# Start-up and tail of a hand-synchronised conditional MLP: on-chip broadcast of the row constants, condition registers loaded one batch ahead, and a reordered last layer for the final batch

A Trainium2 kernel in raw Bass, reviewed for correctness before it was run.

## The reference

~~~python
import numpy as np
import jax
import jax.numpy as jnp
def _softmax(x, axis=-1):
    return jax.nn.softmax(x, axis=axis)
def _gelu(x):
    return jax.nn.gelu(x, approximate=True)
def _silu(x):
    return jax.nn.silu(x)
def _sigmoid(x):
    return jax.nn.sigmoid(x)
def _layernorm(x, axis=-1, eps=1e-05):
    m = jnp.mean(x, axis=axis, keepdims=True)
    v = jnp.var(x, axis=axis, keepdims=True)
    return (x - m) / jnp.sqrt(v + eps)
def _scatter_add(tgt, idx, src, axis=0):
    return tgt.at[idx].add(src)
def _segment_sum(src, seg, n):
    return jax.ops.segment_sum(src, seg, n)
kernel_name = 'mk_cond_seq_d1_seqx_r2_a484a7'
def setup_inputs(seed: int=0):
    np.random.seed(seed)
    _w = jnp.asarray
    def _rec_inputs():
        import jax
        import jax.numpy as jnp
        _rk = jax.random.key(seed)
        x = -7.109e-05 + 0.9999 * jax.random.normal(jax.random.fold_in(_rk, 1), (16, 512, 512), jnp.float32)
        _lenS = 512 - jax.random.randint(jax.random.fold_in(_rk, 7), (16,), 0, max(1, 512 // 4) + 1, jnp.int32)
        _lenS2 = 512 - jax.random.randint(jax.random.fold_in(_rk, 8), (16,), 0, max(1, 512 // 4) + 1, jnp.int32)
        itok_B_0_2 = jax.random.randint(jax.random.fold_in(_rk, 11), (16,), 0, 3, jnp.int32)
        return (x, itok_B_0_2)
    x, itok_B_0_2 = _rec_inputs()
    def _L0_cond_setup():
        import jax, jax.numpy as jnp
        import numpy as np
        H = 512
        EPS = 1e-05
        def _gelu(x):
            return jax.nn.gelu(x, approximate=False)
        key = jax.random.key(seed)
        ks = jax.random.split(key, 16)
        s = 1.0 / np.sqrt(H)
        inp = {'x': jax.random.normal(ks[0], (64, 512, H), dtype=jnp.float32), 'condition': jax.random.randint(ks[1], (64,), 0, 3), 'w1_nr': jax.random.normal(ks[2], (H, H), dtype=jnp.float32) * s, 'b1_nr': jnp.zeros((H,), dtype=jnp.float32), 'w2_nr': jax.random.normal(ks[3], (H, H), dtype=jnp.float32) * s, 'b2_nr': jnp.zeros((H,), dtype=jnp.float32), 'w1_tsr': jax.random.normal(ks[4], (H, H), dtype=jnp.float32) * s, 'b1_tsr': jnp.zeros((H,), dtype=jnp.float32), 'w2_tsr': jax.random.normal(ks[5], (H, H), dtype=jnp.float32) * s, 'b2_tsr': jnp.zeros((H,), dtype=jnp.float32), 'w1_sr': jax.random.normal(ks[6], (H, 2 * H), dtype=jnp.float32) * s, 'b1_sr': jnp.zeros((2 * H,), dtype=jnp.float32), 'w2_sr': jax.random.normal(ks[7], (2 * H, H), dtype=jnp.float32) * (1.0 / np.sqrt(2 * H)), 'b2_sr': jnp.zeros((H,), dtype=jnp.float32), 'w3_sr': jax.random.normal(ks[8], (H, H), dtype=jnp.float32) * s, 'b3_sr': jnp.zeros((H,), dtype=jnp.float32), 'gamma': jnp.ones((H,), dtype=jnp.float32), 'beta': jnp.zeros((H,), dtype=jnp.float32)}
        return inp
    _L0_cond_all = _L0_cond_setup()
    _L0_cond_in = {k: v for k, v in _L0_cond_all.items() if k in ('w1_nr', 'b1_nr', 'w2_nr', 'b2_nr', 'w1_tsr', 'b1_tsr', 'w2_tsr', 'b2_tsr', 'w1_sr', 'b1_sr', 'w2_sr', 'b2_sr', 'w3_sr', 'b3_sr', 'gamma', 'beta')}
    del _L0_cond_all
    return {'x': x, 'itok_B_0_2': itok_B_0_2, 'L0_cond_w1_nr': _L0_cond_in['w1_nr'], 'L0_cond_b1_nr': _L0_cond_in['b1_nr'], 'L0_cond_w2_nr': _L0_cond_in['w2_nr'], 'L0_cond_b2_nr': _L0_cond_in['b2_nr'], 'L0_cond_w1_tsr': _L0_cond_in['w1_tsr'], 'L0_cond_b1_tsr': _L0_cond_in['b1_tsr'], 'L0_cond_w2_tsr': _L0_cond_in['w2_tsr'], 'L0_cond_b2_tsr': _L0_cond_in['b2_tsr'], 'L0_cond_w1_sr': _L0_cond_in['w1_sr'], 'L0_cond_b1_sr': _L0_cond_in['b1_sr'], 'L0_cond_w2_sr': _L0_cond_in['w2_sr'], 'L0_cond_b2_sr': _L0_cond_in['b2_sr'], 'L0_cond_w3_sr': _L0_cond_in['w3_sr'], 'L0_cond_b3_sr': _L0_cond_in['b3_sr'], 'L0_cond_gamma': _L0_cond_in['gamma'], 'L0_cond_beta': _L0_cond_in['beta']}
def reference(x, itok_B_0_2, L0_cond_w1_nr, L0_cond_b1_nr, L0_cond_w2_nr, L0_cond_b2_nr, L0_cond_w1_tsr, L0_cond_b1_tsr, L0_cond_w2_tsr, L0_cond_b2_tsr, L0_cond_w1_sr, L0_cond_b1_sr, L0_cond_w2_sr, L0_cond_b2_sr, L0_cond_w3_sr, L0_cond_b3_sr, L0_cond_gamma, L0_cond_beta):
    import jax
    import jax.numpy as jnp
    def _L0_cond_ref(x, condition, w1_nr, b1_nr, w2_nr, b2_nr, w1_tsr, b1_tsr, w2_tsr, b2_tsr, w1_sr, b1_sr, w2_sr, b2_sr, w3_sr, b3_sr, gamma, beta):
        import jax, jax.numpy as jnp
        import numpy as np
        H = 512
        EPS = 1e-05
        def _gelu(x):
            return jax.nn.gelu(x, approximate=False)
        out_nr = _gelu(jnp.einsum('bth,hk->btk', x, w1_nr) + b1_nr)
        out_nr = jnp.einsum('bth,hk->btk', out_nr, w2_nr) + b2_nr
        out_tsr = _gelu(jnp.einsum('bth,hk->btk', x, w1_tsr) + b1_tsr)
        out_tsr = jnp.einsum('bth,hk->btk', out_tsr, w2_tsr) + b2_tsr
        h = _gelu(jnp.einsum('bth,hk->btk', x, w1_sr) + b1_sr)
        h = _gelu(jnp.einsum('bth,hk->btk', h, w2_sr) + b2_sr)
        out_sr = jnp.einsum('bth,hk->btk', h, w3_sr) + b3_sr
        c = condition[:, None, None]
        out = jnp.where(c == 0, out_nr, jnp.where(c == 1, out_tsr, jnp.where(c == 2, out_sr, jnp.zeros_like(x))))
        y = x + out
        mu = jnp.mean(y, axis=-1, keepdims=True)
        var = jnp.mean((y - mu) ** 2, axis=-1, keepdims=True)
        return (y - mu) * jax.lax.rsqrt(var + EPS) * gamma + beta
    x = _L0_cond_ref(x, itok_B_0_2, L0_cond_w1_nr, L0_cond_b1_nr, L0_cond_w2_nr, L0_cond_b2_nr, L0_cond_w1_tsr, L0_cond_b1_tsr, L0_cond_w2_tsr, L0_cond_b2_tsr, L0_cond_w1_sr, L0_cond_b1_sr, L0_cond_w2_sr, L0_cond_b2_sr, L0_cond_w3_sr, L0_cond_b3_sr, L0_cond_gamma, L0_cond_beta)
    return x
_drawn_inputs = setup_inputs
def setup_inputs(seed=0):
    import zlib
    import numpy as np
    out = dict(_drawn_inputs(seed))
    spreads = {'L0_cond_b1_nr': (0.0, 0.1),
     'L0_cond_b2_nr': (0.0, 0.1),
     'L0_cond_b1_tsr': (0.0, 0.332),
     'L0_cond_b2_tsr': (0.0, 0.1),
     'L0_cond_b1_sr': (0.0, 0.319),
     'L0_cond_b2_sr': (0.0, 0.1),
     'L0_cond_b3_sr': (0.0, 0.1),
     'L0_cond_gamma': (1.0, 0.2),
     'L0_cond_beta': (0.0, 0.1)}
    factors = {}
    for name, (base, spread) in spreads.items():
        noise = np.random.default_rng([zlib.crc32(name.encode()), seed]).standard_normal(out[name].shape)
        drawn = base * np.exp(spread * noise) if base else spread * noise
        out[name] = jnp.asarray(drawn.astype(out[name].dtype))
    for name, factor in factors.items():
        out[name] = (out[name] * factor).astype(out[name].dtype)
    return out
~~~

## The kernel before

This version passed the check below.

~~~python
from contextlib import ExitStack
import concourse.bass as bass
from concourse import mybir
P = 128
NBATCH = 16
T = 512
H = 512
HC = H // P
TT = T // P
EPS = 1e-5
NR, TSR, SR, NONE = 0, 1, 2, 3
W1, W2, W3 = {NR: 0, SR: 8, TSR: 28}, {NR: 4, SR: 16, TSR: 32}, {SR: 24}
N_WCHUNK = 36
B1, B2 = {NR: 0, TSR: 4, SR: 8}, {SR: 16}
N_BCOL = 20
R_GAMMA, R_BETA, N_ROW = 3, 4, 5
PAIRS = {"nr": 0, "sr": 4, "tsr": 14}
EARLY = [("x0", 0), ("nr", 0), ("x0", 1), ("nr", 1), ("nr", 2), ("nr", 3),
         ("sr", 0), ("sr", 1), ("sr", 2), ("sr", 3)]
EARLY_SLOTS = [0, 1, 2, 3, 4, 0, 1, 2, 3, 4]
N_PROLOGUE = 6
SR_REST = [("sr", n) for n in range(4, 10)]
X1, TSR_ALL = [("x1", 0), ("x1", 1)], [("tsr", n) for n in range(4)]
def late_loads(kind):
    if kind == NR:
        return list(zip(X1 + SR_REST + TSR_ALL, [0, 1] + [2, 0, 1, 2, 0, 1] + [2, 0, 1, 2]))
    return list(zip(SR_REST + TSR_ALL + X1, [2, 0, 1, 2, 0, 1] + [2, 0, 1, 2] + [0, 1]))
def late_splits(kind):
    rest = EARLY[N_PROLOGUE:]
    if kind == NR:
        return rest[:1], [rest[1:3], rest[3:], [], []], SR_REST[4:]
    return rest + SR_REST, [[]] * 8, []
def conditional_mlp(nc, x, x_t, cond, weights, bias_cols, rows, out):
    fp32, fp32r, i32 = mybir.dt.float32, mybir.dt.float32r, mybir.dt.int32
    ALU, ACT = mybir.AluOpType, mybir.ActivationFunctionType
    ctx = ExitStack()
    with ctx:
        def sb(name, shape, dt=fp32):
            return ctx.enter_context(nc.sbuf_tensor(name, shape, dt))
        def sem(name):
            return ctx.enter_context(nc.semaphore(name))
        w_hi = sb("w_hi", [P, N_WCHUNK, H], fp32r)
        w_lo = sb("w_lo", [P, N_WCHUNK, H], fp32r)
        stage = sb("stage", [P, 3, 2, T])
        x_hi = sb("x_hi", [P, HC, T], fp32r)
        x_lo = sb("x_lo", [P, HC, T], fp32r)
        g_hi = sb("g_hi", [P, 4, T], fp32r)
        g_lo = sb("g_lo", [P, 4, T], fp32r)
        y = sb("y", [P, TT, H])
        row = sb("row", [P, N_ROW, H])
        bcol = sb("bcol", [P, N_BCOL])
        cond_sb = sb("cond_sb", [1, NBATCH], i32)
        bn = sb("bn", [P, TT, 6])
        mv = sb("mv", [P, TT, 2])
        var_eps = sb("var_eps", [P, TT])
        rstd = sb("rstd", [P, TT])
        power = sb("power", [P, TT])
        bank = [ctx.enter_context(nc.psum_tensor(f"bank{i}", [P, 512], fp32)) for i in range(8)]
        g_hi32 = g_hi[:, :, :].bitcast(fp32)
        x_hi32 = x_hi[:, :, :].bitcast(fp32)
        w_hi32 = w_hi[:, :, :].bitcast(fp32)
        s_const = sem("s_const")
        s_cond = sem("s_cond")
        s_bias = sem("s_bias")
        s_affine = sem("s_affine")
        s_power = sem("s_power")
        s_full = [sem(f"s_full{i}") for i in range(5)]
        s_tsr = [sem(f"s_tsr{i}") for i in range(4)]
        s_hi = sem("s_hi")
        s_split = {g: sem(f"s_split_{g}") for g in ("x0", "x1", "nr", "sr", "tsr")}
        s_xs = sem("s_xs")
        s_stage = sem("s_stage")
        s_h = sem("s_h")
        s_g = sem("s_g")
        s_gs = sem("s_gs")
        s_y = sem("s_y")
        s_acc = sem("s_acc")
        s_row = [sem(f"s_row{t}") for t in range(TT)]
        s_xb = sem("s_xb")
        s_ev = sem("s_ev")
        s_bn = sem("s_bn")
        s_mv = sem("s_mv")
        s_var = sem("s_var")
        s_own = sem("s_own")
        s_rstd = sem("s_rstd")
        s_rstd_end = sem("s_rstd_end")
        s_v = sem("s_v")
        s_v_end = sem("s_v_end")
        s_n = sem("s_n")
        s_fin = sem("s_fin")
        s_out = [sem(f"s_out{t}") for t in range(TT)]
        def take(eng, s, n=1):
            eng.wait_ge(s, n)
            eng.sem_inc(s, -n)
        def dispatch(eng, b, body):
            c = eng.value_load(cond_sb[0:1, bass.ds(b, 1)])
            with eng.If(c == NR):
                body(NR)
            with eng.Else():
                with eng.If(c == SR):
                    body(SR)
                with eng.Else():
                    with eng.If(c == TSR):
                        body(TSR)
                    with eng.Else():
                        body(NONE)
        def over_batches(eng, step):
            step(0, True, False)
            with eng.Fori(1, NBATCH - 1) as b:
                step(b, False, False)
            step(NBATCH - 1, False, True)
        def slot(s):
            return stage[:, s, :, :] if s < 3 else y[:, 2 * (s - 3):2 * (s - 3) + 2, :]
        def n_hidden(kind):
            return {NR: 4, TSR: 4, SR: 8, NONE: 0}[kind]
        def hidden_bank(kind, j):
            if kind != SR:
                return j
            return (3, 2)[j] if j < 2 else 4 + (j - 2) % 4
        def operand(item):
            group, n = item
            if group in PAIRS:
                n += PAIRS[group]
            c = slice(2 * n, 2 * n + 2)
            if group in PAIRS:
                return w_hi[:, c, :], w_lo[:, c, :], w_hi32[:, c, :]
            return x_hi[:, c, :], x_lo[:, c, :], x_hi32[:, c, :]
        def slot_of(kind):
            return {**dict(zip(EARLY, EARLY_SLOTS)), **dict(late_loads(kind))}
        block = ctx.enter_context(nc.Block())
        @block.sync
        def _(eng):
            x_rows = x.rearrange("b (p c) h -> b p c h", c=TT)
            out_rows = out.rearrange("b (p c) h -> b p c h", c=TT)
            x_halves = x_t.rearrange("b f p n -> (b f) p n")
            eng.dma_start(cond_sb[:, :], cond.rearrange("(a b) -> a b", a=1)).then_inc(s_cond, 16)
            def load_slot(s, src, full=None):
                eng.dma_start(slot(s), src.rearrange("p (c n) -> p c n", c=2)).then_inc(full or s_full[s], 16)
            def tile_of(dram, b, t):
                return dram[bass.ds(b, 1), :, t, :].rearrange("a p h -> p (a h)")
            def store(b, t):
                take(eng, s_fin)
                eng.dma_start(tile_of(out_rows, b, t), y[:, t, :]).then_inc(s_out[t], 16)
            def load_row(b, t):
                eng.dma_start(y[:, t, :], tile_of(x_rows, b, t)).then_inc(s_row[t], 16)
            def load_item(item, s, former):
                group, n = item
                if former:
                    eng.wait_ge(s_split[former[0]], former[1] + 1)
                load_slot(s, weights[PAIRS[group] + n] if group in PAIRS else x_halves[n + (2 if group == "x1" else 0)],
                          s_tsr[n] if group == "tsr" else None)
            def load_broadcast(first, end, s):
                eng.dma_start(row[:, first:end, :], rows.rearrange("(a r) h -> a r h", a=1)[:, first:end, :].to_broadcast(
                    [P, end - first, H])).then_inc(s, 16)
            in_slot = {}
            for i, (item, s) in enumerate(zip(EARLY, EARLY_SLOTS)):
                load_item(item, s, in_slot.get(s))
                in_slot[s] = item
                if i == 2:
                    eng.dma_start(bcol[:, :], bias_cols).then_inc(s_const, 16)
            def body(kind):
                held = dict(in_slot)
                for i, (item, s) in enumerate(late_loads(kind)):
                    if i == 2:
                        load_broadcast(0, R_GAMMA, s_bias)
                        for t in range(TT):
                            if t % 2 == 0:
                                y_item = in_slot[3 + t // 2]
                                eng.wait_ge(s_split[y_item[0]], y_item[1] + 1)
                            load_row(0, t)
                    if i == 4:
                        load_broadcast(R_GAMMA, N_ROW, s_affine)
                    load_item(item, s, held[s])
                    held[s] = item
                for f in range(2):
                    eng.wait_ge(s_split[held[f][0]], held[f][1] + 1)
            dispatch(eng, 0, body)
            def step(b, last=False):
                if not last:
                    for f in range(2):
                        take(eng, s_stage)
                        load_slot(f, x_halves[bass.ds(b * 2 + (2 + f), 1), :, :].rearrange("a p n -> p (a n)"))
                def reload(t):
                    take(eng, s_out[t], 16)
                    load_row(b, t)
                for t in range(TT):
                    store(b - 1, t)
                    if t >= 2:
                        reload(t - 2)
                reload(2)
                reload(3)
            with eng.Fori(1, NBATCH - 1) as b:
                step(b)
            step(NBATCH - 1, True)
            for t in range(TT):
                store(NBATCH - 1, t)
            for t in range(TT):
                take(eng, s_out[t], 16)
        @block.tensor
        def _(eng):
            def product(dst, a_hi, a_lo, b_hi, b_lo, first, final):
                eng.matmul(dst, a_hi, b_hi, start=first, stop=False)
                eng.matmul(dst, a_hi, b_lo, start=False, stop=False)
                return eng.matmul(dst, a_lo, b_hi, start=False, stop=final)
            def layer1(kind, j, staged=False):
                dst, n = bank[hidden_bank(kind, j)][:, :], bass.ts(j % HC, P)
                wide = 2 if kind == SR else 1
                for c in range(HC):
                    if staged and c % 2 == 0:
                        eng.wait_ge(s_split["x0"], c // 2 + 1)
                        eng.wait_ge(s_split["nr"], c // 2 + 1)
                    w = W1[kind] + wide * c + j // HC
                    last = product(dst, w_hi[:, w, n], w_lo[:, w, n], x_hi[:, c, :], x_lo[:, c, :], c == 0, c == HC - 1)
                last.then_inc(s_h, 1)
            def layer2_sr(j, i):
                w, n = W2[SR] + j, bass.ts(i, P)
                return product(bank[i][:, :], w_hi[:, w, n], w_lo[:, w, n], g_hi[:, j % 4, :], g_lo[:, j % 4, :], j == 0, j == 7)
            def last_layer(w, claim):
                def add(j, t):
                    n = bass.ts(t, P)
                    return product(bank[4 + t][:, :], g_hi[:, j, n], g_lo[:, j, n], w_hi[:, w + j, :], w_lo[:, w + j, :], j == 0, j == HC - 1)
                for j in range(2):
                    take(eng, s_gs)
                    for t in range(TT):
                        if claim and j == 0:
                            take(eng, s_acc)
                        add(j, t)
                take(eng, s_gs, 2)
                for t in range(TT):
                    add(2, t)
                    add(3, t).then_inc(s_y, 1)
            def step(b, first, last):
                def body(kind):
                    if not first:
                        for f in range(2):
                            take(eng, s_xs)
                            eng.sem_inc(s_stage, 1)
                    if kind == NONE:
                        return
                    if kind == SR:
                        eng.wait_ge(s_split["sr"], 4)
                    if kind == TSR:
                        eng.wait_ge(s_split["tsr"], 4)
                    if first and kind != NR:
                        eng.wait_ge(s_split["x0"], 2)
                    if kind != SR:
                        for j in range(HC):
                            layer1(kind, j, staged=first and kind == NR and j == 0)
                        if kind == NR:
                            eng.wait_ge(s_split["nr"], 4)
                        last_layer(W2[kind], claim=True)
                        return
                    for j in range(4):
                        if j == 2:
                            take(eng, s_acc, 4)
                        layer1(kind, j)
                    eng.wait_ge(s_split["sr"], 8)
                    for j in range(6):
                        if j != 1:
                            take(eng, s_gs)
                        for i in range(HC):
                            if j == 0 and i == 2:
                                take(eng, s_gs)
                            layer2_sr(j, i)
                        if j + 4 < 8:
                            layer1(kind, j + 4)
                    take(eng, s_gs, 2)
                    for i in range(HC):
                        layer2_sr(6, i)
                        layer2_sr(7, i).then_inc(s_h, 1)
                    eng.wait_ge(s_split["sr"], 10)
                    last_layer(W3[SR], claim=False)
                dispatch(eng, b, body)
            eng.wait_ge(s_cond, 16)
            eng.sem_inc(s_acc, 4)
            over_batches(eng, step)
        @block.scalar
        def _(eng):
            def hi_slot(s, dst):
                take(eng, s_full[s], 16)
                eng.copy(dst, slot(s)).then_inc(s_hi, 1)
            def split_item(item, s):
                hi_slot(s, operand(item)[0])
            def gelu(psum, slot, col, landed=1):
                if landed:
                    take(eng, s_h, landed)
                b = bcol[:, col:col + 1]
                eng.activation(g_hi[:, slot, :], psum, ACT.Gelu, bias=b)
                eng.activation(psum, psum, ACT.Gelu, bias=b).then_inc(s_g, 1)
            def step(b, first, last):
                def body(kind):
                    before, behind, final = late_splits(kind) if first else ([], [[]] * 8, [])
                    slots = slot_of(kind)
                    for item in before:
                        split_item(item, slots[item])
                    for j in range(n_hidden(kind)):
                        gelu(bank[hidden_bank(kind, j)][:, :], j % 4, B1[kind] + j)
                        for item in behind[j]:
                            split_item(item, slots[item])
                    if first:
                        for item in X1:
                            split_item(item, slots[item])
                        for item in SR_REST[:4] if kind == NR else []:
                            split_item(item, slots[item])
                    elif not last:
                        for f in range(2):
                            hi_slot(f, x_hi[:, 2 * f:2 * f + 2, :])
                    if kind == SR:
                        for i in range(HC):
                            gelu(bank[i][:, :], i, B2[SR] + i, (1, 1, 2, 0)[i])
                    if last:
                        return
                    for t in range(TT):
                        take(eng, s_v)
                        take(eng, s_rstd)
                        eng.activation(y[:, t, :], y[:, t, :], ACT.Copy, scale=rstd[:, t:t + 1]).then_inc(s_n, 1)
                    for item in final:
                        split_item(item, slots[item])
                dispatch(eng, b, body)
            for item, s in zip(EARLY[:N_PROLOGUE], EARLY_SLOTS):
                split_item(item, s)
            eng.wait_ge(s_const, 16)
            eng.wait_ge(s_cond, 16)
            over_batches(eng, step)
        @block.vector
        def _(eng):
            def lo_slot(s, lo, hi32):
                take(eng, s_hi)
                return eng.tensor_tensor(lo, slot(s), hi32, ALU.subtract)
            def split_item(item, s):
                _, lo, hi32 = operand(item)
                lo_slot(s, lo, hi32).then_inc(s_split[item[0]], 1)
            def lo_chunk(psum, slot):
                take(eng, s_g)
                eng.tensor_tensor(g_lo[:, slot, :], psum, g_hi32[:, slot, :], ALU.subtract).then_inc(s_gs, 1)
            def residual(kind, t):
                take(eng, s_xb)
                if kind != NONE:
                    take(eng, s_y)
                    eng.tensor_tensor(y[:, t, :], bank[4 + t][:, :], y[:, t, :], ALU.add).then_inc(s_ev, 1)
            def stats(kind, t):
                if kind != NONE:
                    take(eng, s_ev)
                    eng.sem_inc(s_acc, 1)
                eng.bn_stats(bn[:, t, :], y[:, t, :]).then_inc(s_bn, 1)
            def moments(kind, t):
                take(eng, s_bn)
                eng.bn_aggr(mv[:, t, :], bn[:, t, :]).then_inc(s_mv, 1)
            def centre(kind, t, done):
                take(eng, s_mv)
                eng.sem_inc(s_var, 1)
                eng.scalar_tensor_tensor(out=y[:, t, :], in0=y[:, t, :], scalar=mv[:, t, 0:1], in1=row[:, R_GAMMA, :],
                                         op0=ALU.subtract, op1=ALU.mult).then_inc(done, 1)
            def finish(t):
                take(eng, s_v_end)
                take(eng, s_rstd_end)
                eng.scalar_tensor_tensor(out=y[:, t, :], in0=y[:, t, :], scalar=rstd[:, t:t + 1], in1=row[:, R_BETA, :],
                                         op0=ALU.mult, op1=ALU.add).then_inc(s_fin, 1)
            def step(b, first, last):
                def body(kind):
                    before, behind, final = late_splits(kind) if first else ([], [[]] * 8, [])
                    slots = slot_of(kind)
                    for item in before:
                        split_item(item, slots[item])
                    for j in range(n_hidden(kind)):
                        lo_chunk(bank[hidden_bank(kind, j)][:, :], j % 4)
                        for item in behind[j]:
                            split_item(item, slots[item])
                    if first:
                        for item in X1:
                            split_item(item, slots[item])
                        eng.wait_ge(s_split["x1"], 2)
                        eng.sem_inc(s_xs, 2)
                        for item in SR_REST[:4] if kind == NR else []:
                            split_item(item, slots[item])
                        eng.wait_ge(s_affine, 16)
                    elif not last:
                        for f in range(2):
                            c = slice(2 * f, 2 * f + 2)
                            lo_slot(f, x_lo[:, c, :], x_hi32[:, c, :]).then_inc(s_xs, 1)
                    if kind == SR:
                        for i in range(HC):
                            lo_chunk(bank[i][:, :], i)
                    if last:
                        for t in range(TT + 1):
                            if t < TT:
                                residual(kind, t)
                            if t > 0:
                                finish_later = t - 1
                                centre(kind, finish_later, s_v_end)
                            if t < TT:
                                stats(kind, t)
                                moments(kind, t)
                            if t > 0:
                                finish(t - 1)
                        return
                    for t in range(0, TT, 2):
                        residual(kind, t)
                        residual(kind, t + 1)
                        stats(kind, t)
                        stats(kind, t + 1)
                        moments(kind, t)
                        moments(kind, t + 1)
                        centre(kind, t, s_v)
                        centre(kind, t + 1, s_v)
                    for item in final:
                        split_item(item, slots[item])
                dispatch(eng, b, body)
            for item, s in zip(EARLY[:N_PROLOGUE], EARLY_SLOTS):
                split_item(item, s)
            eng.wait_ge(s_cond, 16)
            over_batches(eng, step)
        @block.gpsimd
        def _(eng):
            eng.memset(power[:, :], -0.5).then_inc(s_power, 1)
            eng.wait_ge(s_power, 1)
            eng.wait_ge(s_cond, 16)
            eng.wait_ge(s_bias, 16)
            def step(b, first, last):
                def body(kind):
                    def split_tsr():
                        for item in TSR_ALL:
                            hi, lo, hi32 = operand(item)
                            s = slot_of(kind)[item]
                            eng.wait_ge(s_tsr[item[1]], 16)
                            eng.tensor_copy(hi, slot(s)).then_inc(s_own, 1)
                            take(eng, s_own)
                            eng.tensor_tensor(lo, slot(s), hi32, ALU.subtract).then_inc(s_split["tsr"], 1)
                    for t in range(TT):
                        take(eng, s_row[t], 16)
                        if kind == NONE:
                            eng.sem_inc(s_xb, 1)
                        else:
                            eng.tensor_tensor(y[:, t, :], y[:, t, :], row[:, kind, :], ALU.add).then_inc(s_xb, 1)
                    if first and kind != NR:
                        split_tsr()
                    n = 1 if last else 2
                    for t in range(0, TT, n):
                        take(eng, s_var, n)
                        eng.tensor_scalar(var_eps[:, t:t + n], mv[:, t:t + n, 1], EPS, None, ALU.add).then_inc(s_own, 1)
                        take(eng, s_own)
                        eng.tensor_tensor(rstd[:, t:t + n], var_eps[:, t:t + n], power[:, t:t + n], ALU.pow).then_inc(
                            s_rstd_end if last else s_rstd, n)
                    for t in range(0 if last else TT):
                        take(eng, s_n)
                        eng.tensor_tensor(y[:, t, :], y[:, t, :], row[:, R_BETA, :], ALU.add).then_inc(s_fin, 1)
                    if first and kind == NR:
                        split_tsr()
                dispatch(eng, b, body)
            over_batches(eng, step)
def kernel(x, itok_B_0_2, L0_cond_w1_nr, L0_cond_b1_nr, L0_cond_w2_nr, L0_cond_b2_nr, L0_cond_w1_tsr, L0_cond_b1_tsr,
           L0_cond_w2_tsr, L0_cond_b2_tsr, L0_cond_w1_sr, L0_cond_b1_sr, L0_cond_w2_sr, L0_cond_b2_sr, L0_cond_w3_sr,
           L0_cond_b3_sr, L0_cond_gamma, L0_cond_beta):
    import numpy as np
    import concourse.bacc as bacc
    from concourse.bass_utils import run_bass_kernel_spmd
    x = np.ascontiguousarray(x)
    def by_column(w):
        h, n = w.shape
        return np.asarray(w).reshape(P, HC, n // H, H).transpose(1, 2, 0, 3).reshape(-1, P, H)
    def by_chunk(w):
        return np.asarray(w).reshape(-1, P, H)
    chunks = np.concatenate([
        by_column(L0_cond_w1_nr), by_chunk(L0_cond_w2_nr), by_column(L0_cond_w1_sr), by_chunk(L0_cond_w2_sr),
        by_chunk(L0_cond_w3_sr), by_column(L0_cond_w1_tsr), by_chunk(L0_cond_w2_tsr)])
    arrays = {
        "x": x,
        "x_t": np.ascontiguousarray(
            x.reshape(NBATCH, P, TT, P, HC).transpose(0, 4, 3, 2, 1).reshape(NBATCH, 2, 2, P, T).transpose(0, 1, 3, 2, 4)
        ).reshape(NBATCH, 2, P, 2 * T),
        "cond": np.ascontiguousarray(itok_B_0_2),
        "weights": np.ascontiguousarray(chunks.reshape(N_WCHUNK // 2, 2, P, H).transpose(0, 2, 1, 3)).reshape(-1, P, 2 * H),
        "bias_cols": np.ascontiguousarray(np.concatenate([
            np.asarray(L0_cond_b1_nr), np.asarray(L0_cond_b1_tsr), np.asarray(L0_cond_b1_sr), np.asarray(L0_cond_b2_sr)]).reshape(N_BCOL, P).T),
        "rows": np.stack([np.asarray(a) for a in (L0_cond_b2_nr, L0_cond_b2_tsr, L0_cond_b3_sr, L0_cond_gamma, L0_cond_beta)]),
    }
    nc = bacc.Bacc("TRN2", target_bir_lowering=False, num_devices=1)
    args = [nc.dram_tensor(n, a.shape, mybir.dt.from_np(a.dtype), kind="ExternalInput").ap() for n, a in arrays.items()]
    out = nc.dram_tensor("out", x.shape, mybir.dt.float32, kind="ExternalOutput").ap()
    conditional_mlp(nc, *args, out)
    result = run_bass_kernel_spmd(nc, [arrays], core_ids=[0])
    return result.results[0]["out"]
~~~

## The change

The revision shortens the start and end of the kernel. The bias, gamma and beta rows now arrive once in partition 0 and are spread to all partitions by GpSimd, and the small loads move behind the first four large ones. Each engine keeps the condition in a register, and the four that go through `over_batches` fetch the next batch's value inside the current batch's branch. In the last batch the final layer finishes the first two row tiles before it starts the other two, so the normalisation tail can begin sooner, and in the NR start two more weight splits move behind the first batch's normalisation.

~~~diff
--- before.py
+++ after.py
@@ -27,9 +27,9 @@
     return list(zip(SR_REST + TSR_ALL + X1, [2, 0, 1, 2, 0, 1] + [2, 0, 1, 2] + [0, 1]))
 def late_splits(kind):
     rest = EARLY[N_PROLOGUE:]
     if kind == NR:
-        return rest[:1], [rest[1:3], rest[3:], [], []], SR_REST[4:]
+        return rest[:1], [rest[1:3], rest[3:], [], []], SR_REST[2:]
     return rest + SR_REST, [[]] * 8, []
 def conditional_mlp(nc, x, x_t, cond, weights, bias_cols, rows, out):
     fp32, fp32r, i32 = mybir.dt.float32, mybir.dt.float32r, mybir.dt.int32
     ALU, ACT = mybir.AluOpType, mybir.ActivationFunctionType
@@ -60,10 +60,10 @@
         x_hi32 = x_hi[:, :, :].bitcast(fp32)
         w_hi32 = w_hi[:, :, :].bitcast(fp32)
         s_const = sem("s_const")
         s_cond = sem("s_cond")
-        s_bias = sem("s_bias")
-        s_affine = sem("s_affine")
+        s_row0 = sem("s_row0")
+        s_rows = sem("s_rows")
         s_power = sem("s_power")
         s_full = [sem(f"s_full{i}") for i in range(5)]
         s_tsr = [sem(f"s_tsr{i}") for i in range(4)]
         s_hi = sem("s_hi")
@@ -74,9 +74,9 @@
         s_g = sem("s_g")
         s_gs = sem("s_gs")
         s_y = sem("s_y")
         s_acc = sem("s_acc")
-        s_row = [sem(f"s_row{t}") for t in range(TT)]
+        s_row = [sem(f"s_x_row{t}") for t in range(TT)]
         s_xb = sem("s_xb")
         s_ev = sem("s_ev")
         s_bn = sem("s_bn")
         s_mv = sem("s_mv")
@@ -91,25 +91,34 @@
         s_out = [sem(f"s_out{t}") for t in range(TT)]
         def take(eng, s, n=1):
             eng.wait_ge(s, n)
             eng.sem_inc(s, -n)
-        def dispatch(eng, b, body):
-            c = eng.value_load(cond_sb[0:1, bass.ds(b, 1)])
-            with eng.If(c == NR):
+        def dispatch(eng, c, body):
+            with eng.If_cmp(c, NR, "IS_EQ"):
                 body(NR)
             with eng.Else():
-                with eng.If(c == SR):
+                with eng.If_cmp(c, SR, "IS_EQ"):
                     body(SR)
                 with eng.Else():
-                    with eng.If(c == TSR):
+                    with eng.If_cmp(c, TSR, "IS_EQ"):
                         body(TSR)
                     with eng.Else():
                         body(NONE)
         def over_batches(eng, step):
-            step(0, True, False)
+            eng.wait_ge(s_cond, 16)
+            c = eng.alloc_register(f"condition_{eng.engine.name}")
+            eng.reg_load(c, cond_sb[0:1, 0:1])
+            def run(b, first, last):
+                body = step(b, first, last)
+                def with_next(kind):
+                    if not last:
+                        eng.reg_load(c, cond_sb[0:1, bass.ds(b + 1, 1)])
+                    body(kind)
+                dispatch(eng, c, with_next)
+            run(0, True, False)
             with eng.Fori(1, NBATCH - 1) as b:
-                step(b, False, False)
-            step(NBATCH - 1, False, True)
+                run(b, False, False)
+            run(NBATCH - 1, False, True)
         def slot(s):
             return stage[:, s, :, :] if s < 3 else y[:, 2 * (s - 3):2 * (s - 3) + 2, :]
         def n_hidden(kind):
             return {NR: 4, TSR: 4, SR: 8, NONE: 0}[kind]
@@ -132,9 +141,8 @@
         def _(eng):
             x_rows = x.rearrange("b (p c) h -> b p c h", c=TT)
             out_rows = out.rearrange("b (p c) h -> b p c h", c=TT)
             x_halves = x_t.rearrange("b f p n -> (b f) p n")
-            eng.dma_start(cond_sb[:, :], cond.rearrange("(a b) -> a b", a=1)).then_inc(s_cond, 16)
             def load_slot(s, src, full=None):
                 eng.dma_start(slot(s), src.rearrange("p (c n) -> p c n", c=2)).then_inc(full or s_full[s], 16)
             def tile_of(dram, b, t):
                 return dram[bass.ds(b, 1), :, t, :].rearrange("a p h -> p (a h)")
@@ -148,34 +156,33 @@
                 if former:
                     eng.wait_ge(s_split[former[0]], former[1] + 1)
                 load_slot(s, weights[PAIRS[group] + n] if group in PAIRS else x_halves[n + (2 if group == "x1" else 0)],
                           s_tsr[n] if group == "tsr" else None)
-            def load_broadcast(first, end, s):
-                eng.dma_start(row[:, first:end, :], rows.rearrange("(a r) h -> a r h", a=1)[:, first:end, :].to_broadcast(
-                    [P, end - first, H])).then_inc(s, 16)
             in_slot = {}
             for i, (item, s) in enumerate(zip(EARLY, EARLY_SLOTS)):
                 load_item(item, s, in_slot.get(s))
                 in_slot[s] = item
-                if i == 2:
+                if i == 3:
+                    eng.dma_start(cond_sb[:, :], cond.rearrange("(a b) -> a b", a=1)).then_inc(s_cond, 16)
                     eng.dma_start(bcol[:, :], bias_cols).then_inc(s_const, 16)
+                    eng.dma_start(row[0:1, :, :], rows.rearrange("(a r) h -> a r h", a=1)).then_inc(s_row0, 16)
             def body(kind):
                 held = dict(in_slot)
                 for i, (item, s) in enumerate(late_loads(kind)):
                     if i == 2:
-                        load_broadcast(0, R_GAMMA, s_bias)
                         for t in range(TT):
                             if t % 2 == 0:
                                 y_item = in_slot[3 + t // 2]
                                 eng.wait_ge(s_split[y_item[0]], y_item[1] + 1)
                             load_row(0, t)
-                    if i == 4:
-                        load_broadcast(R_GAMMA, N_ROW, s_affine)
                     load_item(item, s, held[s])
                     held[s] = item
                 for f in range(2):
                     eng.wait_ge(s_split[held[f][0]], held[f][1] + 1)
-            dispatch(eng, 0, body)
+            eng.wait_ge(s_cond, 16)
+            c = eng.alloc_register("condition_SP")
+            eng.reg_load(c, cond_sb[0:1, 0:1])
+            dispatch(eng, c, body)
             def step(b, last=False):
                 if not last:
                     for f in range(2):
                         take(eng, s_stage)
@@ -214,22 +221,25 @@
                 last.then_inc(s_h, 1)
             def layer2_sr(j, i):
                 w, n = W2[SR] + j, bass.ts(i, P)
                 return product(bank[i][:, :], w_hi[:, w, n], w_lo[:, w, n], g_hi[:, j % 4, :], g_lo[:, j % 4, :], j == 0, j == 7)
-            def last_layer(w, claim):
+            def last_layer(w, claim, last):
                 def add(j, t):
                     n = bass.ts(t, P)
                     return product(bank[4 + t][:, :], g_hi[:, j, n], g_lo[:, j, n], w_hi[:, w + j, :], w_lo[:, w + j, :], j == 0, j == HC - 1)
-                for j in range(2):
-                    take(eng, s_gs)
-                    for t in range(TT):
-                        if claim and j == 0:
-                            take(eng, s_acc)
-                        add(j, t)
-                take(eng, s_gs, 2)
-                for t in range(TT):
-                    add(2, t)
-                    add(3, t).then_inc(s_y, 1)
+                order = ([(j, t) for t in range(2) for j in range(3)] + [(3, 0), (3, 1)] +
+                         [(j, t) for t in range(2, 4) for j in range(4)] if last else
+                         [(j, t) for j in range(2) for t in range(TT)] + [(j, t) for t in range(TT) for j in (2, 3)])
+                seen = 0
+                for j, t in order:
+                    if j == seen:
+                        take(eng, s_gs)
+                        seen += 1
+                    if claim and j == 0:
+                        take(eng, s_acc)
+                    sums = add(j, t)
+                    if j == HC - 1:
+                        sums.then_inc(s_y, 1)
             def step(b, first, last):
                 def body(kind):
                     if not first:
                         for f in range(2):
@@ -247,9 +257,9 @@
                         for j in range(HC):
                             layer1(kind, j, staged=first and kind == NR and j == 0)
                         if kind == NR:
                             eng.wait_ge(s_split["nr"], 4)
-                        last_layer(W2[kind], claim=True)
+                        last_layer(W2[kind], claim=True, last=last)
                         return
                     for j in range(4):
                         if j == 2:
                             take(eng, s_acc, 4)
@@ -268,11 +278,10 @@
                     for i in range(HC):
                         layer2_sr(6, i)
                         layer2_sr(7, i).then_inc(s_h, 1)
                     eng.wait_ge(s_split["sr"], 10)
-                    last_layer(W3[SR], claim=False)
-                dispatch(eng, b, body)
-            eng.wait_ge(s_cond, 16)
+                    last_layer(W3[SR], claim=False, last=last)
+                return body
             eng.sem_inc(s_acc, 4)
             over_batches(eng, step)
         @block.scalar
         def _(eng):
@@ -299,9 +308,9 @@
                             split_item(item, slots[item])
                     if first:
                         for item in X1:
                             split_item(item, slots[item])
-                        for item in SR_REST[:4] if kind == NR else []:
+                        for item in SR_REST[:2] if kind == NR else []:
                             split_item(item, slots[item])
                     elif not last:
                         for f in range(2):
                             hi_slot(f, x_hi[:, 2 * f:2 * f + 2, :])
@@ -315,13 +324,12 @@
                         take(eng, s_rstd)
                         eng.activation(y[:, t, :], y[:, t, :], ACT.Copy, scale=rstd[:, t:t + 1]).then_inc(s_n, 1)
                     for item in final:
                         split_item(item, slots[item])
-                dispatch(eng, b, body)
+                return body
             for item, s in zip(EARLY[:N_PROLOGUE], EARLY_SLOTS):
                 split_item(item, s)
             eng.wait_ge(s_const, 16)
-            eng.wait_ge(s_cond, 16)
             over_batches(eng, step)
         @block.vector
         def _(eng):
             def lo_slot(s, lo, hi32):
@@ -370,11 +378,11 @@
                         for item in X1:
                             split_item(item, slots[item])
                         eng.wait_ge(s_split["x1"], 2)
                         eng.sem_inc(s_xs, 2)
-                        for item in SR_REST[:4] if kind == NR else []:
-                            split_item(item, slots[item])
-                        eng.wait_ge(s_affine, 16)
+                        for item in SR_REST[:2] if kind == NR else []:
+                            split_item(item, slots[item])
+                        eng.wait_ge(s_rows, 1)
                     elif not last:
                         for f in range(2):
                             c = slice(2 * f, 2 * f + 2)
                             lo_slot(f, x_lo[:, c, :], x_hi32[:, c, :]).then_inc(s_xs, 1)
@@ -404,19 +412,20 @@
                         centre(kind, t, s_v)
                         centre(kind, t + 1, s_v)
                     for item in final:
                         split_item(item, slots[item])
-                dispatch(eng, b, body)
+                return body
             for item, s in zip(EARLY[:N_PROLOGUE], EARLY_SLOTS):
                 split_item(item, s)
-            eng.wait_ge(s_cond, 16)
             over_batches(eng, step)
         @block.gpsimd
         def _(eng):
             eng.memset(power[:, :], -0.5).then_inc(s_power, 1)
             eng.wait_ge(s_power, 1)
-            eng.wait_ge(s_cond, 16)
-            eng.wait_ge(s_bias, 16)
+            eng.wait_ge(s_row0, 16)
+            eng.partition_broadcast(row[:, :, :].rearrange("p r h -> p (r h)"), row[0:1, :, :].rearrange("p r h -> p (r h)"),
+                                    P).then_inc(s_rows, 1)
+            eng.wait_ge(s_rows, 1)
             def step(b, first, last):
                 def body(kind):
                     def split_tsr():
                         for item in TSR_ALL:
@@ -445,9 +454,9 @@
                         take(eng, s_n)
                         eng.tensor_tensor(y[:, t, :], y[:, t, :], row[:, R_BETA, :], ALU.add).then_inc(s_fin, 1)
                     if first and kind == NR:
                         split_tsr()
-                dispatch(eng, b, body)
+                return body
             over_batches(eng, step)
 def kernel(x, itok_B_0_2, L0_cond_w1_nr, L0_cond_b1_nr, L0_cond_w2_nr, L0_cond_b2_nr, L0_cond_w1_tsr, L0_cond_b1_tsr,
            L0_cond_w2_tsr, L0_cond_b2_tsr, L0_cond_w1_sr, L0_cond_b1_sr, L0_cond_w2_sr, L0_cond_b2_sr, L0_cond_w3_sr,
            L0_cond_b3_sr, L0_cond_gamma, L0_cond_beta):
~~~

## The check

The check is the build for the chip, then a run in the instruction-level simulator with its race detector on. The run must end, and the outputs must be finite and agree with the reference within bounds. The ways it can end:

A. it passes
B. a data race: two accesses to the same memory (SBUF, PSUM or DRAM) that nothing orders, a PSUM bank conflict among them
C. a semaphore race: a wait that different increments can meet, or an increment or clear that is not ordered with a wait and can change what the wait sees
D. deadlock or hang: instructions wait on each other for ever, whether the build finds the cycle, the simulator stops, or the run times out
E. NaN or inf turns up in an output or on the way
F. wrong values: finite, but they differ from the reference by more than the check allows
G. a read of memory that was never written or still holds another tile's data, or an access out of bounds
H. the build refuses the kernel: no space, an operand or instruction that the hardware rules do not allow, or a check of the builder such as low-precision accumulation
I. the chip stops the program with an error

## The review, before the run

**Row constants.** Sync writes `row[0:1, :, :]` and raises `s_row0` by 16. GpSimd waits for 16, runs `partition_broadcast`, which raises `s_rows` by 1, and then waits for that before its own reads of `row[:, kind, :]`. Pool instructions are not a barrier between the Q7 cores (the Trainium skill, "GPSIMD Engine Reference"), so this self-wait is needed and present. VectorE reads gamma and beta only after `eng.wait_ge(s_rows, 1)`, which sits under `if first` for every kind. `s_rows` is never decremented, so two waiters are safe. ScalarE does not read `row`. Input and output overlap in partition 0, but the value written there is the value read. 5 x 512 fp32 matches on both sides. The rename to `s_x_row{t}` avoids a clash with `s_row0`.

**Condition register.** Every engine passes `eng.wait_ge(s_cond, 16)` before its first `reg_load`; Sync has its own wait. Batch 0 uses element 0 and each arm loads `b + 1`. In the loop b is 1 to 14, giving 2 to 15; the last batch loads nothing. All 16 elements are covered and no index passes 15. The reload overwrites `c` inside an arm already taken, and the later compares sit in `Else` blocks that this path skips. `If_cmp` takes the register itself, so no cached value goes stale. The four `step` functions that `over_batches` calls all now `return body`. What is left is how the builder handles `b + 1` in four arms and a register carried round the loop.

**Start order.** The condition load is issued after item 3. The later early loads wait only for splits of items 0 to 4, all in the prologue (`EARLY[:N_PROLOGUE]`), which does not need the condition. There is no cycle.

**NR splits.** ScalarE and VectorE both do `sr` 4 and 5 after `X1`, then 6 to 9 at the end, so `s_hi` pairs in the same order. Sync puts sr7 in slot 2 after split count 5, sr8 in slot 0 after 6, and sr9 in slot 1 after 7. The last now waits for the final phase. That phase needs only batch 0's normalisation, which needs the x rows; these were issued earlier, after counts 3 and 4. The TSR loads wait for 8, 9 and 10, and GpSimd reaches `split_tsr` after its own finish adds. Nothing in batch 0 waits for sr6 to sr9 beforehand. An SR batch 1 waits on PE for 4, 8 and 10, all of which arrive.

**Last layer.** In the usual order, `s_gs` is taken at (0,0), (1,0), (2,0) and (3,0): four takes, the same total as before. In the last batch the order is (0,0) (1,0) (2,0) (0,1) (1,1) (2,1) (3,0) (3,1), then tiles 2 and 3. `seen` rises at (0,0), (1,0), (2,0) and (3,0), so again four takes, each before the first use of chunk j.

`s_acc` is taken once per t in rising t, the order in which VectorE releases banks 4 to 7. For SR, `take(eng, s_acc, 4)` comes earlier and all eight hidden `s_gs` counts (5 + 1 + 2) are taken before this layer, so banks 4 to 7 are free. Each bank has one open group, with j in rising order, `start` at 0 and `stop` at 3. `s_y` rises for t = 0, 1, 2, 3, and VectorE reads bank 4 + t while PE writes other banks. The sums per bank keep their order, so numerics do not change.

**Other counts.** `sem_inc(s_acc, 4)` now precedes the condition wait. VectorE's first increment follows `s_y`, hence follows PE. `s_xs`, `s_stage`, `s_out` and the x-slot reuse are untouched. SBUF and semaphore totals stay the same.

**Least trust.** `partition_broadcast` in place on 2560 elements, because its operand rules and any library need are not visible here. Next is the dynamic `reg_load` inside the branch arms.

Chances: A 82%, B 3%, C 1%, D 3%, E 1%, F 3%, G 1%, H 5%, I 1%.

Forecast: A

## The result

The version passed the check.

## Why

No run with a part left out is shown, so the explanation rests on the code and on one pass.

**Row constants.** Sync writes partition 0 with `eng.dma_start(row[0:1, :, :], ...)` and raises `s_row0` by 16. GpSimd passes `eng.wait_ge(s_row0, 16)` before `partition_broadcast`, which raises `s_rows` by 1. GpSimd's second wait, `eng.wait_ge(s_rows, 1)`, comes before its reads of `row[:, kind, :]`. VectorE's wait on `s_rows` stands under `if first`, outside any test of `kind`, and ahead of `centre`. `s_rows` is never lowered, so both waits see 1. VectorE's wait is a second guard: `residual` takes `s_xb`, which GpSimd raises after its own wait on `s_rows`, so `centre` would follow the broadcast even without it (not run).

**Condition register.** All five engines wait for `s_cond` at 16 before the first `reg_load`. `with_next` reloads `c` inside an arm that is already chosen, and the other compares stand in `Else`. A reload before `dispatch` would have run batch b with the condition of batch b + 1 (not run). `if not last` keeps the index `b + 1` within 1 to 15. `If_cmp` is given the register `c` itself, not a value built from it.

**NR splits.** Three places moved together: `SR_REST[2:]` in `late_splits`, and `SR_REST[:2]` in ScalarE and in VectorE. Had VectorE kept `[:4]`, it would stop at the `s_hi` take for sr6, before its `centre` calls. ScalarE would stand at `take(eng, s_v)`, ahead of its `final` loop. VectorE would wait for the sr6 copy and ScalarE for a `centre`, for ever (not run). Had only `late_splits` stayed at `[4:]`, sr6 and sr7 would never be split. The split of sr8 would then bring the count to 7 and release the load of sr9 over the unsplit sr6, and Sync's load of tsr1 would wait for count 9, which never comes (not run).

In the code as written, Sync issues the four `load_row(0, t)` before sr4. Its later stop at sr9 therefore holds back nothing that batch 0's normalisation needs. GpSimd reaches `split_tsr` after its `s_fin` adds. It can split tsr0 on `s_tsr[0]` alone, which frees slot 2 for tsr3. Sync's closing waits, for TSR counts 2 and 3, then follow.

**Last layer.** The final order is (0,0) (1,0) (2,0) (0,1) (1,1) (2,1) (3,0) (3,1), then tiles 2 and 3. `if j == seen` takes `s_gs` once at the first use of each chunk, four in all. For NR and TSR, `s_acc` is taken at (0,t) for t rising, the order in which `stats` releases it; SR takes all four earlier. In every bank j runs 0 to 3, so `start` comes first and `stop` last. Placing (1,t) ahead of (0,t) would let the start flag discard that partial sum: the Trainium skill, "PSUM — Partial Sum Buffer", says the first matmul's flag clears the written bits and overwrites (not run).

**What the evidence does not settle.** The conditions drawn are 0, 1 or 2, so the `NONE` arms were not run with this input. Batch 0 and batch 15 each have one kind, and neither is printed. At most one start arm and one tail arm executed per engine, so the new NR split order may not have been exercised at all. The rules of `partition_broadcast` are known only from its acceptance here. No timing is shown.

## On a chip

A pass in the simulator does not show that `partition_broadcast` with output over its own input partition is safe on silicon; the code relies on it and nothing shown describes the instruction. The Trainium skill, "GPSIMD Engine Reference", says consecutive Pool instructions do not order the Q7 cores, and the wait on `s_rows` covers that between instructions but not inside the broadcast.

## The review in hindsight

The forecast was right. The deciding steps were counts: four `s_gs` takes in both orders of the last layer, each "before the first use of chunk j", and the split waits 5, 6 and 7 followed through to batch 0's x rows, "issued earlier, after counts 3 and 4". Those close two ways to fail, a hang in the NR start and a chunk read too early. The register was closed by its place: the reload sits in an arm already taken.

One link was left out. The review lists the TSR loads that wait for 8, 9 and 10, but not the fourth, which waits for TSR count 1, nor Sync's closing waits on TSR counts 2 and 3. They hold, because GpSimd, once in `split_tsr`, needs `s_tsr[0]` alone to split tsr0, and the splits of tsr1 and tsr2 follow.

Naming `partition_broadcast` as the place of least trust was fair: its operand rules could not be read from the code, and the pass shows only that build and simulator accept this use.

## What to carry to other kernels

When hand-synchronised work moves from one phase to another, change every engine's list together, then follow each count that a later load waits for back to an engine that can reach it. When the order of matmuls changes, check per bank that the chunk with the start flag still comes first, and that each chunk's wait precedes its first use. When a register is reloaded ahead of time, check that no later compare of the same batch reads it on the path taken and that the last trip loads nothing. For code that branches on input data, ask which arms the checked input can reach.
